# A VectorE block transpose of the identity added at the head of the attention phase's vector program

A Trainium2 kernel in raw Bass, reviewed for correctness before it was run.

## The reference

~~~python
import numpy as np
import jax
import jax.numpy as jnp
def _softmax(x, axis=-1):
    return jax.nn.softmax(x, axis=axis)
def _gelu(x):
    return jax.nn.gelu(x, approximate=True)
def _silu(x):
    return jax.nn.silu(x)
def _sigmoid(x):
    return jax.nn.sigmoid(x)
def _layernorm(x, axis=-1, eps=1e-05):
    m = jnp.mean(x, axis=axis, keepdims=True)
    v = jnp.var(x, axis=axis, keepdims=True)
    return (x - m) / jnp.sqrt(v + eps)
def _scatter_add(tgt, idx, src, axis=0):
    return tgt.at[idx].add(src)
def _segment_sum(src, seg, n):
    return jax.ops.segment_sum(src, seg, n)
kernel_name = 'mk_xattn_ffn_d1_seqx_r2_847cc9'
def setup_inputs(seed: int=0):
    np.random.seed(seed)
    _w = jnp.asarray
    def _rec_inputs():
        import jax
        import jax.numpy as jnp
        _rk = jax.random.key(seed)
        x = 0.0002417 + 0.9998 * jax.random.normal(jax.random.fold_in(_rk, 1), (8, 512, 512), jnp.float32)
        _lenS = 512 - jax.random.randint(jax.random.fold_in(_rk, 7), (8,), 0, max(1, 512 // 4) + 1, jnp.int32)
        _lenS2 = 512 - jax.random.randint(jax.random.fold_in(_rk, 8), (8,), 0, max(1, 512 // 4) + 1, jnp.int32)
        _ctx_1024P = jax.random.normal(jax.random.fold_in(_rk, 11), (8, 16, 512), jnp.float32)
        _ctx_1024c = jax.random.dirichlet(jax.random.fold_in(_rk, 511), 0.3 * jnp.ones((16,), jnp.float32), (8, 512))
        _ctx_1024t = jnp.einsum('bsk,bkd->bsd', _ctx_1024c, _ctx_1024P)
        _ctx_1024t = _ctx_1024t * jax.lax.rsqrt(jnp.mean(jnp.square(_ctx_1024t)) + 1e-12) * 0.953939
        ctx_1024 = -0.000125008 + 0.999885 * (_ctx_1024t + 0.3 * jax.random.normal(jax.random.fold_in(_rk, 611), (8, 512, 512), jnp.float32))
        _validS = jnp.arange(512)[None, :] < _lenS[:, None]
        _validS2 = jnp.arange(512)[None, :] < _lenS2[:, None]
        _causal = jnp.tril(jnp.ones((512, 512), dtype=bool))
        mask_BxSxS2_bk1 = jnp.broadcast_to(_validS2[:, None, :], (8, 512, 512))
        return (x, ctx_1024, mask_BxSxS2_bk1)
    x, ctx_1024, mask_BxSxS2_bk1 = _rec_inputs()
    def _L0_xattn_setup():
        import jax, jax.numpy as jnp
        import numpy as np
        NEG_INF = -1000000000.0
        key = jax.random.key(seed)
        kv, kk, kq, km, kw, kb = jax.random.split(key, 6)
        B, Lq, Lk, D = (8, 512, 2048, 512)
        v = jax.random.normal(kv, (B, Lk, D), dtype=jnp.float32)
        k = jax.random.normal(kk, (B, Lk, D), dtype=jnp.float32)
        q = jax.random.normal(kq, (B, Lq, D), dtype=jnp.float32)
        mask = jax.random.randint(km, (B, Lq, Lk), 0, 2) > 0
        W_merge = jax.random.normal(kw, (D, D), dtype=jnp.float32) / np.sqrt(D)
        b_merge = jax.random.normal(kb, (D,), dtype=jnp.float32) * 0.02
        return {'v': v, 'k': k, 'q': q, 'mask': mask, 'W_merge': W_merge, 'b_merge': b_merge}
    _L0_xattn_all = _L0_xattn_setup()
    _L0_xattn_in = {k: v for k, v in _L0_xattn_all.items() if k in ('W_merge', 'b_merge')}
    del _L0_xattn_all
    def _L0_ffn_setup():
        import jax, jax.numpy as jnp
        import numpy as np
        QMAX = 127.0
        def _ste_round(v):
            return v + jax.lax.stop_gradient(jnp.round(v) - v)
        def _act_fake_quant(x, clip_factor):
            scale = jax.nn.sigmoid(clip_factor) * jnp.max(jnp.abs(x)) / QMAX
            return jnp.clip(_ste_round(x / scale), -QMAX - 1.0, QMAX) * scale
        def _weight_fake_quant(w):
            scale = jnp.max(jnp.abs(w), axis=1, keepdims=True) / QMAX
            return jnp.clip(_ste_round(w / scale), -QMAX - 1.0, QMAX) * scale
        key = jax.random.key(seed)
        k1, k2, k3, k4 = jax.random.split(key, 4)
        B, S, H, I = (8, 4096, 512, 1408)
        return {'x': jax.random.normal(k1, (B, S, H), dtype=jnp.float32), 'clip_x': jnp.full((1,), 4.0, dtype=jnp.float32), 'clip_down': jnp.full((1,), 4.0, dtype=jnp.float32), 'w_gate': jax.random.normal(k2, (I, H), dtype=jnp.float32) * 0.02, 'w_up': jax.random.normal(k3, (I, H), dtype=jnp.float32) * 0.02, 'w_down': jax.random.normal(k4, (H, I), dtype=jnp.float32) * 0.02}
    _L0_ffn_all = _L0_ffn_setup()
    _L0_ffn_in = {k: v for k, v in _L0_ffn_all.items() if k in ('clip_x', 'clip_down', 'w_gate', 'w_up', 'w_down')}
    del _L0_ffn_all
    return {'x': x, 'ctx_1024': ctx_1024, 'mask_BxSxS2_bk1': mask_BxSxS2_bk1, 'L0_xattn_W_merge': _L0_xattn_in['W_merge'], 'L0_xattn_b_merge': _L0_xattn_in['b_merge'], 'L0_ffn_clip_x': _L0_ffn_in['clip_x'], 'L0_ffn_clip_down': _L0_ffn_in['clip_down'], 'L0_ffn_w_gate': _L0_ffn_in['w_gate'], 'L0_ffn_w_up': _L0_ffn_in['w_up'], 'L0_ffn_w_down': _L0_ffn_in['w_down']}
def reference(x, ctx_1024, mask_BxSxS2_bk1, L0_xattn_W_merge, L0_xattn_b_merge, L0_ffn_clip_x, L0_ffn_clip_down, L0_ffn_w_gate, L0_ffn_w_up, L0_ffn_w_down):
    import jax
    import jax.numpy as jnp
    def _L0_xattn_ref(v, k, q, mask, W_merge, b_merge):
        import jax, jax.numpy as jnp
        import numpy as np
        NEG_INF = -1000000000.0
        d_k = q.shape[-1]
        scale = 1.0 / jnp.sqrt(jnp.asarray(d_k, dtype=q.dtype))
        scores = jnp.einsum('bqd,bkd->bqk', q, k) * scale
        scores = jnp.where(mask, jnp.asarray(NEG_INF, dtype=scores.dtype), scores)
        att_map = jax.nn.softmax(scores, axis=-1)
        atted = jnp.einsum('bqk,bkd->bqd', att_map, v)
        atted = jnp.swapaxes(atted, -1, -2)
        return jnp.einsum('bdl,ol->bdo', atted, W_merge) + b_merge
    def _L0_ffn_ref(x, clip_x, clip_down, w_gate, w_up, w_down):
        import jax, jax.numpy as jnp
        import numpy as np
        QMAX = 127.0
        def _ste_round(v):
            return v + jax.lax.stop_gradient(jnp.round(v) - v)
        def _act_fake_quant(x, clip_factor):
            scale = jax.nn.sigmoid(clip_factor) * jnp.max(jnp.abs(x)) / QMAX
            return jnp.clip(_ste_round(x / scale), -QMAX - 1.0, QMAX) * scale
        def _weight_fake_quant(w):
            scale = jnp.max(jnp.abs(w), axis=1, keepdims=True) / QMAX
            return jnp.clip(_ste_round(w / scale), -QMAX - 1.0, QMAX) * scale
        xq = _act_fake_quant(x, clip_x[0])
        gate = jnp.einsum('bsh,ih->bsi', xq, _weight_fake_quant(w_gate))
        up = jnp.einsum('bsh,ih->bsi', xq, _weight_fake_quant(w_up))
        h = _act_fake_quant(jax.nn.silu(gate) * up, clip_down[0])
        return jnp.einsum('bsi,hi->bsh', h, _weight_fake_quant(w_down))
    x = x + _L0_xattn_ref(ctx_1024, ctx_1024, _layernorm(x, axis=-1), mask_BxSxS2_bk1, L0_xattn_W_merge, L0_xattn_b_merge)
    x = x + _L0_ffn_ref(_layernorm(x, axis=-1), L0_ffn_clip_x, L0_ffn_clip_down, L0_ffn_w_gate, L0_ffn_w_up, L0_ffn_w_down)
    return x
_drawn_inputs = setup_inputs
def setup_inputs(seed=0):
    import zlib
    import numpy as np
    out = dict(_drawn_inputs(seed))
    spreads = {}
    factors = {'L0_xattn_b_merge': 2.882}
    for name, (base, spread) in spreads.items():
        noise = np.random.default_rng([zlib.crc32(name.encode()), seed]).standard_normal(out[name].shape)
        drawn = base * np.exp(spread * noise) if base else spread * noise
        out[name] = jnp.asarray(drawn.astype(out[name].dtype))
    for name, factor in factors.items():
        out[name] = (out[name] * factor).astype(out[name].dtype)
    return out
~~~

## The kernel before

This version passed the check below.

Parts that the change does not touch are left out, as marked.

~~~python
from contextlib import ExitStack
import concourse.bass as bass
from concourse import mybir
F32 = mybir.dt.float32
F32R = mybir.dt.float32r
F16 = mybir.dt.float16
BF16 = mybir.dt.bfloat16
U8 = mybir.dt.uint8
I8 = mybir.dt.int8
ALU = mybir.AluOpType
ACT = mybir.ActivationFunctionType
AX_X = mybir.AxisListType.X
ALL_MAX = bass.bass_isa.ReduceOp.max
P = 128
LOWEST = -3.0e38
MASKED = -2.0 ** 100
ROUND = 12582912.0
QMAX = 127.0
EPS = 1e-5
def cross_attention_ffn(nc, x, context, mask, w_merge, b_merge, clip_x, clip_down,
                        w_gate, w_up, w_down, out):
    B, L, D = x.shape
    I = w_gate.shape[0]
    T = L // P
    NI = I // P
    SCALE = float(D) ** -0.5
# ... lines 27 to 31 left out
    x1_dram = nc.dram_tensor("x1_dram", (B, P, T * D), F32, kind="Internal").ap()
    h_dram = nc.dram_tensor("h_dram", (B, P, NI * L), F32, kind="Internal").ap()
    d_scale_dram = nc.dram_tensor("d_scale_dram", (T, P), F32, kind="Internal").ap()
    with ExitStack() as whole:
        def keep(name, shape, dt):
            return whole.enter_context(nc.sbuf_tensor(name, shape, dt))
        ident = keep("ident", [P, P], F32)
        ident16 = keep("ident16", [P, P], F16)
        gu_T = keep("gu_T", [P, 2, T, I], F16)
# ... lines 41 to 50 left out
        x_back = whole.enter_context(nc.semaphore("x_back"))
        x_free = [whole.enter_context(nc.semaphore(f"x_free{i}")) for i in range(3)]
        def attention():
            with ExitStack() as ctx:
                def sb(name, shape, dt):
                    return ctx.enter_context(nc.sbuf_tensor(name, shape, dt))
                def pb(name, shape, dt):
                    return ctx.enter_context(nc.psum_tensor(name, shape, dt))
                def sem(name):
                    return ctx.enter_context(nc.semaphore(name))
# ... lines 61 to 67 left out
                c_hi, c_lo = sb("c_hi", [P, T, D], F32R), sb("c_lo", [P, T, D], F32R)
                probs = [sb(f"probs{i}", [P, L], F32) for i in range(3)]
                p_hi, p_lo = sb("p_hi", [P, T, L], F32R), sb("p_lo", [P, T, L], F32R)
                g_hi, g_lo = sb("g_hi", [P, T, D], F32R), sb("g_lo", [P, T, D], F32R)
                wm_hi, wm_lo = sb("wm_hi", [P, T, D], F32R), sb("wm_lo", [P, T, D], F32R)
                bias = sb("bias", [P, D], F32)
                WCOLS = max(4 * D, 2 * D + I)
# ... lines 75 to 118 left out
                w_maxed, w_step, w_inved, w_rounded, w16, w_done = (
                    sem("w_maxed"), sem("w_step"), sem("w_inved"), sem("w_rounded"), sem("w16"),
                    sem("w_done"))
                clip_exp, clip_add, clip_rec, clip_made = (
                    sem("clip_exp"), sem("clip_add"), sem("clip_rec"), sem("clip_made"))
                warmed, far_half = sem("warmed"), sem("far_half")
                block = ctx.enter_context(nc.Block())
                Q1_AFTER = ((), (0, 1), (2,), (3,))
                FIRST_TURNS = (0, T, 1, 2, 3, T + 1, T + 2, T + 3)
# ... lines 128 to 133 left out
                FIRST_ROWS = ((0, 1), (1, 2), (2, T))
# ... lines 135 to 253 left out
                def _(gp):
# ... lines 255 to 284 left out
                    nc.gpsimd.memset(minus_half[:], -0.5).then_inc(consts, 1)
                    nc.gpsimd.memset(ident[:], 0.0).then_inc(consts, 1)
                    gp.wait_ge(consts, 2)
                    nc.gpsimd.affine_select(out=ident[:], in_=ident[:], compare_op=ALU.not_equal, fill=1.0,
                                            base=0, pattern=[[-1, P]], channel_multiplier=1).then_inc(consts, 1)
                    gp.wait_ge(consts, 3)
                    nc.gpsimd.tensor_copy(ident16[:], ident[:]).then_inc(consts, 1)
                    first_rstd(0)
                    first_rstd(1)
# ... lines 294 to 307 left out
                def _(act):
# ... lines 309 to 316 left out
                    def exps(n, t):
                        act.wait_ge(nmaxed, T * n + t + 1)
                        nc.scalar.activation(probs[t % 3][:], probs[t % 3][:], ACT.Exp, bias=nmax[:, t:t + 1],
                                             scale=SCALE, accum_out=rsum[:, t:t + 1]).then_inc(exped, 1)
                    def probs_hi(n, t):
                        act.wait_ge(rinved, T * n + t + 1)
                        if n and t == 0:
                            act.wait_ge(g_done, T * n)
                        nc.scalar.activation(p_hi[:, t, :], probs[t % 3][:], ACT.Copy,
                                             scale=rinv[:, t:t + 1]).then_inc(p_hid, 1)
                    def mixed_hi(n, k):
# ... lines 328 to 346 left out
                                act.wait_ge(c0_in[t], 16)
                        nc.scalar.activation(c_hi[:], cx[n % 2][:], ACT.Copy).then_inc(c_hid, 1)
                    def weights_round(n):
                        act.wait_ge(w_inved, through(n, parts))
                        if n:
                            act.wait_ge(w16, n)
                        for g in range(2):
                            for i in gu_tiles(n):
                                cols = gu_columns(n, g, i)
                                nc.scalar.activation(w8[:, cols], wst[:, cols], ACT.Copy,
                                                     scale=gu_inv[:, g, i:i + 1]).then_inc(w_rounded, 1)
                        if n % 2:
                            r, cols = down_tile(n), down_columns(n)
                            nc.scalar.activation(w8[:, cols], wst[:, cols], ACT.Copy,
                                                 scale=d_inv[:, r:r + 1]).then_inc(w_rounded, 1)
                    act.wait_ge(consts, 4)
                    nc.scalar.activation(expc[:, 0:1], minus_half[:, 0:1], ACT.Exp).then_inc(warmed, 1)
                    for g in FIRST_TURNS[:T + 1]:
                        transposed_hi(0, g)
                    norm1(0, 1)
                    transposed_hi(0, T + 1)
                    norm1(0, 2)
                    norm1(0, 3)
                    for n in range(B):
                        last, start = n == B - 1, n == 0
                        for t in range(T):
                            exps(n, t)
                            if start:
                                if t < 2:
                                    transposed_hi(0, T + 2 + t)
                                probs_hi(n, t)
                                for k in ((0,), (1,), (2, 3), ())[t]:
                                    merge_hi(k)
                            elif t:
                                probs_hi(n, t - 1)
                        if not start:
                            probs_hi(n, T - 1)
                        if not last:
                            for k in range(T):
                                transposed_hi(n + 1, k)
                                if not start:
                                    norm1(n + 1, k)
                        if start:
                            for t in range(T):
                                norm1(n + 1, t)
                        context_hi(n)
                        for k in range(T):
                            if start:
                                mixed_hi(n, k)
                                for g in Q1_AFTER[k]:
                                    transposed_hi(n + 1, T + g)
                            else:
                                if not last:
                                    transposed_hi(n + 1, T + k)
                                mixed_hi(n, k)
                        weights_round(n)
                        if start:
                            act.wait_ge(const_in, 48)
                            act.wait_ge(warmed, 1)
                            nc.scalar.activation(expc[:], clips[:], ACT.Exp, scale=-1.0).then_inc(clip_exp, 1)
                @block.vector
                def _(dve):
                    def transposed_lo(n, g):
                        dve.wait_ge(t_hi, turns(n, g))
                        hi, lo = (cT_hi, cT_lo) if g < T else (qT_hi, qT_lo)
                        r = slice(g % T * P, (g % T + 1) * P)
                        nc.vector.tensor_tensor(lo[:, :, r], turn_bank(n, g)[:].rearrange("p (h l) -> p h l", h=T),
                                                hi[:, :, r].bitcast(F32), ALU.subtract).then_inc(t_lo, 1)
                    def merge_lo(k):
                        dve.wait_ge(wm_hid, k + 1)
                        nc.vector.tensor_tensor(wm_lo[:, k, :], merge_bank(k)[:], wm_hi[:, k, :].bitcast(F32),
                                                ALU.subtract).then_inc(wm_ready, 1)
                    def first_stats(k):
                        a, b = FIRST_ROWS[k]
                        for t in range(a, b):
                            dve.wait_ge(x0_in[t], 16)
                            nc.vector.bn_stats(st1[:, t, :], xs[0][:, t, :]).then_inc(stat1, 1)
                        for t in range(a, b):
                            dve.wait_ge(stat1, t + 1)
                            nc.vector.bn_aggr(mv1[:, t, :], st1[:, t, :]).then_inc(mean1, 1)
                        dve.wait_ge(mean1, b)
                        nc.vector.tensor_scalar_add(ve1[:, a:b], mv1[:, a:b, 1], EPS).then_inc(var1, 1)
                    def first_bias(k):
                        a, b = FIRST_ROWS[k]
                        dve.wait_ge(rstd1_made, k + 1)
                        nc.vector.scalar_tensor_tensor(nmr1[:, a:b], mv1[:, a:b, 0], -1.0, rstd1[:, a:b], ALU.mult,
                                                       ALU.mult).then_inc(nmr1_made, 1)
                    def row_stats1(n, a, b):
                        if a == 0:
                            dve.wait_ge(x_in[n % 3], loads_of_x(n))
                        for t in range(a, b):
                            nc.vector.bn_stats(st1[:, t, :], xs[n % 3][:, t, :]).then_inc(stat1, 1)
                        if b < T:
                            return
                        dve.wait_ge(stat1, T * (n + 1))
                        for t in range(T):
                            nc.vector.bn_aggr(mv1[:, t, :], st1[:, t, :]).then_inc(mean1, 1)
                        dve.wait_ge(mean1, T * (n + 1))
                        nc.vector.tensor_scalar_add(ve1[:], mv1[:, :, 1], EPS).then_inc(var1, 1)
                    def row_bias1(n):
                        dve.wait_ge(rstd1_made, n + 3)
                        dve.wait_ge(q_ready, T * n)
                        nc.vector.scalar_tensor_tensor(nmr1[:], mv1[:, :, 0], -1.0, rstd1[:], ALU.mult,
                                                       ALU.mult).then_inc(nmr1_made, 1)
                    def mask_and_max(n, t):
                        dve.wait_ge(s_done, T * n + t + 1)
                        if n == 0 or t == 0:
                            dve.wait_ge(mneg_made, T + n if n else t + 1)
                        if t >= 3:
                            dve.wait_ge(p_ready, T * n + t - 2)
                        nc.vector.tensor_tensor_reduce(
                            out=probs[t % 3][:], in0=mm[t][:], in1=mneg[:, t, :], scale=1.0, scalar=LOWEST,
                            op0=ALU.add, op1=ALU.max, accum_out=rmax[:, t:t + 1]).then_inc(masked, 1)
                        dve.wait_ge(masked, T * n + t + 1)
                        nc.vector.tensor_scalar(nmax[:, t:t + 1], rmax[:, t:t + 1], -SCALE, None,
                                                ALU.mult).then_inc(nmaxed, 1)
                    def invert_sum(n, t):
                        dve.wait_ge(exped, T * n + t + 1)
                        nc.vector.reciprocal(rinv[:, t:t + 1], rsum[:, t:t + 1]).then_inc(rinved, 1)
                    def probs_lo(n, t):
                        dve.wait_ge(p_hid, T * n + t + 1)
                        nc.vector.scalar_tensor_tensor(p_lo[:, t, :], probs[t % 3][:], rinv[:, t:t + 1],
                                                       p_hi[:, t, :].bitcast(F32), ALU.mult,
                                                       ALU.subtract).then_inc(p_ready, 1)
                    def add_residual(m, k):
                        dve.wait_ge(o_done, T * m + k + 1)
                        dve.wait_ge(resid_ready, T * m + k + 1)
                        nc.vector.tensor_tensor_reduce(
                            out=xs[m % 3][:, k, :], in0=mm[k][:], in1=xs[m % 3][:, k, :], scale=1.0, scalar=LOWEST,
                            op0=ALU.add, op1=ALU.max, accum_out=ln2[:, m, 2 * T + k:2 * T + k + 1]).then_inc(x1_made, 1)
                    def row_stats2(m, k):
                        dve.wait_ge(x1_made, T * m + k + 1)
                        nc.vector.bn_stats(st2[:, k, :], xs[m % 3][:, k, :]).then_inc(stat2, 1)
                    def row_min2(m, k):
                        nc.vector.tensor_reduce(ln2[:, m, 3 * T + k:3 * T + k + 1], xs[m % 3][:, k, :], AX_X,
                                                ALU.min).then_inc(min2, 1)
                    def means(m):
                        return ln2[:, m, 0:2 * T].rearrange("p (t two) -> p t two", two=2)
                    def aggregate2(m, k):
                        dve.wait_ge(stat2, T * m + k + 1)
                        nc.vector.bn_aggr(ln2[:, m, 2 * k:2 * k + 2], st2[:, k, :]).then_inc(row2_made, 1)
                    def variances2(m):
                        dve.wait_ge(row2_made, T * (m + 1))
                        nc.vector.tensor_scalar_add(ve2[:, m, :], means(m)[:, :, 1], EPS).then_inc(var2, 1)
                    def mixed_lo(n, k):
                        dve.wait_ge(g_hid, T * n + k + 1)
                        nc.vector.tensor_tensor(g_lo[:, k, :], mm[k][:], g_hi[:, k, :].bitcast(F32),
                                                ALU.subtract).then_inc(g_ready, 1)
                    def weights_scale(n):
                        dve.wait_ge(w_in, through(n, w_loads))
                        tiles, before = gu_tiles(n), through(n - 1, parts)
                        if len(tiles):
                            some = slice(tiles[0], tiles[-1] + 1)
                            nc.vector.tensor_reduce(
                                gu_amax[:, :, some],
                                wst[:, 0:2 * len(tiles) * D].rearrange("p (g t d) -> p g t d", g=2, d=D),
                                AX_X, ALU.max, apply_absolute_value=True).then_inc(w_maxed, 1)
                        if n % 2:
                            r = down_tile(n)
                            nc.vector.tensor_reduce(d_amax[:, r:r + 1], wst[:, down_columns(n)], AX_X, ALU.max,
                                                    apply_absolute_value=True).then_inc(w_maxed, 1)
                        if len(tiles):
                            dve.wait_ge(w_maxed, before + 1)
                            nc.vector.tensor_scalar(gu_scale[:, :, some], gu_amax[:, :, some], 1.0 / QMAX, None,
                                                    ALU.mult).then_inc(w_step, 1)
                        if n % 2:
                            dve.wait_ge(w_maxed, through(n, parts))
                            nc.vector.tensor_scalar(d_step[:, r:r + 1], d_amax[:, r:r + 1], 1.0 / QMAX, None,
                                                    ALU.mult).then_inc(w_step, 1)
                        if len(tiles):
                            dve.wait_ge(w_step, before + 1)
                            nc.vector.reciprocal(gu_inv[:, :, some], gu_scale[:, :, some]).then_inc(w_inved, 1)
                        if n % 2:
                            dve.wait_ge(w_step, through(n, parts))
                            nc.vector.reciprocal(d_inv[:, r:r + 1], d_step[:, r:r + 1]).then_inc(w_inved, 1)
                    def weights16(n):
                        dve.wait_ge(w_rounded, through(n, rounds))
                        cols = slice(0, w_columns(n))
                        nc.vector.tensor_copy(wst16[:, cols], w8[:, cols]).then_inc(w16, 1)
                    def clip_factors():
                        dve.wait_ge(clip_exp, 1)
                        nc.vector.tensor_scalar_add(expc[:], expc[:], 1.0).then_inc(clip_add, 1)
                        dve.wait_ge(clip_add, 1)
                        nc.vector.reciprocal(sig127[:], expc[:]).then_inc(clip_rec, 1)
                        dve.wait_ge(clip_rec, 1)
                        nc.vector.tensor_scalar(sig127[:], sig127[:], 1.0 / QMAX, None, ALU.mult).then_inc(clip_made, 1)
                    def early_distances():
                        mean = ln2[:, 0:B - 1, 0:2 * T].rearrange("p b (t two) -> p b t two", two=2)[:, :, :, 0]
                        high, low = (a[:].rearrange("p (b t) -> p b t", t=T) for a in (far, far2))
                        dve.wait_ge(min2, T * (B - 1))
                        nc.vector.tensor_tensor(high, ln2[:, 0:B - 1, 2 * T:3 * T], mean, ALU.subtract).then_inc(far_half, 1)
                        nc.vector.tensor_tensor(low, mean, ln2[:, 0:B - 1, 3 * T:4 * T], ALU.subtract).then_inc(far_half, 1)
                        dve.wait_ge(far_half, 2)
                        nc.vector.tensor_tensor(far[:], far[:], far2[:], ALU.max).then_inc(far_half, 1)
                        dve.wait_ge(far_half, 3)
                        dve.wait_ge(rstd2_made, B - 1)
                        nc.vector.tensor_tensor(high, high, ln2[:, 0:B - 1, 4 * T:5 * T], ALU.mult).then_inc(far_half, 1)
                        dve.wait_ge(far_half, 4)
                        nc.vector.tensor_reduce(far_end[:, T:T + 1], far[:], AX_X, ALU.max).then_inc(far_half, 1)
                    dve.wait_ge(consts, 4)
                    first_stats(0)
                    first_bias(0)
                    dve.wait_ge(nmr1_made, 1)
                    nc.vector.tensor_scalar(qn[:, 0, :], xs[0][:, 0, :], rstd1[:, 0:1], nmr1[:, 0:1],
                                            ALU.mult, ALU.add).then_inc(q_ready, 1)
                    transposed_lo(0, 0)
                    transposed_lo(0, T)
                    first_stats(1)
                    for g in (1, 2, 3):
                        transposed_lo(0, g)
                    first_bias(1)
                    first_stats(2)
                    first_bias(2)
                    transposed_lo(0, T + 1)
                    for n in range(B):
                        last, start = n == B - 1, n == 0
                        if not start:
                            weights16(n - 1)
                        for t in range(T):
                            mask_and_max(n, t)
                            if start:
                                if t:
                                    probs_lo(n, t - 1)
                                    for k in ((0,), (1,), (2, 3))[t - 1]:
                                        merge_lo(k)
                                invert_sum(n, t)
                                if t < 2:
                                    transposed_lo(0, T + 2 + t)
                            elif t:
                                invert_sum(n, t - 1)
                                if t < 3 and not last:
                                    row_stats1(n + 1, 2 * t - 2, 2 * t)
                                probs_lo(n, t - 1)
                        if start:
                            probs_lo(n, T - 1)
                            row_stats1(n + 1, 0, T)
                            transposed_lo(n + 1, 0)
                            row_bias1(n + 1)
                            for k in range(1, T):
                                transposed_lo(n + 1, k)
                        else:
                            invert_sum(n, T - 1)
                            if not last:
                                row_bias1(n + 1)
                            probs_lo(n, T - 1)
                            for k in range(T):
                                if not last:
                                    transposed_lo(n + 1, k)
                                add_residual(n - 1, k)
                                row_stats2(n - 1, k)
                                row_min2(n - 1, k)
                        weights_scale(n)
                        for k in range(T):
                            if start:
                                mixed_lo(n, k)
                                for g in Q1_AFTER[k]:
                                    transposed_lo(n + 1, T + g)
                            else:
                                if not last:
                                    transposed_lo(n + 1, T + k)
                                mixed_lo(n, k)
                        if start:
                            clip_factors()
                        else:
                            for k in range(T):
                                aggregate2(n - 1, k)
                            variances2(n - 1)
                    weights16(B - 1)
                    early_distances()
                    for k in range(T):
                        add_residual(B - 1, k)
                        row_stats2(B - 1, k)
                        if k:
                            row_min2(B - 1, k - 1)
                            aggregate2(B - 1, k - 1)
                    aggregate2(B - 1, T - 1)
                    variances2(B - 1)
                    row_min2(B - 1, T - 1)
                    nc.vector.tensor_tensor(far_end[:, 0:T], ln2[:, B - 1, 2 * T:3 * T], means(B - 1)[:, :, 0],
                                            ALU.subtract).then_inc(far_half, 1)
                    dve.wait_ge(min2, T * B)
                    nc.vector.tensor_tensor(far_low[:], means(B - 1)[:, :, 0], ln2[:, B - 1, 3 * T:4 * T],
                                            ALU.subtract).then_inc(far_half, 1)
                    dve.wait_ge(far_half, 7)
                    nc.vector.tensor_tensor(far_end[:, 0:T], far_end[:, 0:T], far_low[:], ALU.max).then_inc(far_half, 1)
                @block.tensor
                def _(pe):
                    def transposes(n, g):
                        if g < T:
                            if n == 0:
                                pe.wait_ge(c0_in[g], 16)
                            else:
                                pe.wait_ge(c_in[n % 2], c_loaded(n))
                                if n == 1:
                                    pe.wait_ge(wm_ready, (0, T, 2, 3)[g])
                            src = cx[n % 2]
                        else:
                            pe.wait_ge(q_ready, T * n + g - T + 1)
                            if n:
                                pe.wait_ge(t_lo, turns(n, g - T))
                            elif g == 2 * T - 1:
                                pe.wait_ge(t_lo, turns(n, 0))
                            src = qn
                        for h in range(T):
                            last = nc.tensor.transpose(turn_bank(n, g)[:, h * P:(h + 1) * P],
                                                       src[:, g % T, h * P:(h + 1) * P], ident[:])
                        last.then_inc(t_done, 1)
                    def product(bank, a_hi, a_lo, b_hi, b_lo, m, done, split=None, before=0, turn=None):
                        cols = slice(m * P, (m + 1) * P)
                        for t in range(T):
                            if turn is not None and t == T // 2:
                                transposes(0, turn)
                            if m == 0 and split is not None:
                                pe.wait_ge(split, before + t + 1)
                            nc.tensor.matmul(bank[:], a_hi[:, t, cols], b_hi[:, t, :], start=t == 0, stop=False)
                            nc.tensor.matmul(bank[:], a_hi[:, t, cols], b_lo[:, t, :], start=False, stop=False)
                            last = nc.tensor.matmul(bank[:], a_lo[:, t, cols], b_hi[:, t, :], start=False,
                                                    stop=t == T - 1)
                        last.then_inc(done, 1)
                    def scores(n, k):
                        if n:
                            pe.wait_ge(g_ready, T * (n - 1) + k + 1)
                        pe.wait_ge(t_lo, max(turns(n, T + k), turns(n, T - 1)))
                        product(mm[k], qT_hi, qT_lo, cT_hi, cT_lo, k, s_done,
                                turn=T + k + 1 if n == 0 and k < T - 1 else None)
                    def merged(m, k):
                        if k == 0:
                            pe.wait_ge(c_ready, m + 1)
                        if m < B - 1:
                            pe.wait_ge(masked, T * (m + 1) + k + 1)
                        product(mm[k], c_hi, c_lo, g_hi, g_lo, k, o_done, g_ready, T * m)
                    def mixed(n, k):
                        if n:
                            pe.wait_ge(x1_made, T * (n - 1) + k + 1)
                        elif k == 0:
                            pe.wait_ge(wm_ready, T)
                        product(mm[k], p_hi, p_lo, wm_hi, wm_lo, k, g_done, p_ready, T * n)
                    def merge_transpose(k):
                        if k == 0:
                            pe.wait_ge(wm_in, 16)
                        elif k == T - 1:
                            pe.wait_ge(wm_ready, 1)
                        for o in range(T):
                            last = nc.tensor.transpose(merge_bank(k)[:, o * P:(o + 1) * P],
                                                       xs[2][:, o, k * P:(k + 1) * P], ident[:])
                        last.then_inc(wm_done, 1)
                    pe.wait_ge(consts, 4)
                    for g in FIRST_TURNS[:T + 1]:
                        transposes(0, g)
                    for n in range(B):
                        last, start = n == B - 1, n == 0
                        for k in range(T):
                            scores(n, k)
                            if start:
                                for g in ((0,), (1,), (2, 3), ())[k]:
                                    merge_transpose(g)
                        for k in range(T):
                            if not last:
                                transposes(n + 1, k)
                            if not start:
                                merged(n - 1, k)
                        for k in range(T):
                            if start:
                                mixed(n, k)
                                for g in Q1_AFTER[k]:
                                    transposes(n + 1, T + g)
                            else:
                                if not last:
                                    transposes(n + 1, T + k)
                                mixed(n, k)
                    for k in range(T):
                        merged(B - 1, k)
        def ffn():
            SLOTS = 5
            SPILL = B - SLOTS
            MAXED = ((0, 2, 4), (2, 4, 5), (4, 6, 7), (6, 8, 8), (8, NI - 1, NI - 1), (NI - 1, NI, NI - 1))
            NM = len(MAXED)
            PIECES = ((0, 1), (1, 3), (3, 6), (6, NI))
            NP = len(PIECES)
            with ExitStack() as ctx:
                def sb(name, shape, dt):
                    return ctx.enter_context(nc.sbuf_tensor(name, shape, dt))
                def pb(name, shape, dt):
                    return ctx.enter_context(nc.psum_tensor(name, shape, dt))
                def sem(name):
                    return ctx.enter_context(nc.semaphore(name))
                hid = sb("hid", [P, SLOTS + 1, NI * L], F32)
                scratch = hid[:, SLOTS, :].bitcast(F16)
                xi = scratch[:, 0:T * D].rearrange("p (t d) -> p t d", t=T)
                xT = [scratch[:, (1 + i) * T * D:(2 + i) * T * D].rearrange("p (h l) -> p h l", h=T) for i in range(2)]
                silu = [scratch[:, 3 * T * D + 2 * i * L:3 * T * D + 2 * (i + 1) * L].bitcast(F32) for i in range(3)]
                hq = [gu_T[:, i].rearrange("p h i -> p (h i)").rearrange("p (i l) -> p i l", l=L) for i in range(2)]
                xr = [xq, x1]
                SILU_AT = [i % 2 for i in range(NI - 1)] + [(NI - 1) % 2 if NI % 2 == 0 else 2]
                y8 = sb("y8", [P, T, D], I8)
                h8 = sb("h8", [P, NI, L], I8)
                rest = hid[:, SLOTS, :]
                ring = [xq, x1, *(rest[:, i * T * D:(i + 1) * T * D].rearrange("p (t d) -> p t d", t=T) for i in range(2))]
                yd = rest[:, 2 * T * D:2 * T * D + 3 * D].rearrange("p (t d) -> p t d", t=3)
                done0 = sb("done0", [P, 1], F32)
                q_mul = sb("q_mul", [P, B * T], F32)
# ... lines 748 to 1005 left out
                def _(pe):
# ... lines 1007 to 1032 left out
                    pe.wait_ge(top_made, 1)
                    nc.tensor.transpose(tp[0][0:1, 0:P], tops[:], ident[:]).then_inc(top_turned, 1)
                    pe.wait_ge(top_spread, 1)
                    nc.tensor.transpose(tp[1][:, 0:1], top_row[:], ident[0:1, 0:1]).then_inc(top_back, 1)
                    turn(0, 0)
                    def step(b, p):
# ... lines 1039 to 1064 left out
_INS = ['x', 'ctx_1024', 'mask_BxSxS2_bk1', 'L0_xattn_W_merge', 'L0_xattn_b_merge', 'L0_ffn_clip_x',
        'L0_ffn_clip_down', 'L0_ffn_w_gate', 'L0_ffn_w_up', 'L0_ffn_w_down']
_OUTS = [((8, 512, 512), 'float32')]
def kernel(**inputs):
# ... lines 1069 to 1074 left out
    for name in _INS:
        a = _np.ascontiguousarray(inputs[name])
        arrays[f"in_{name}_dram"] = a
        args.append(nc.dram_tensor(f"in_{name}_dram", a.shape, _mybir.dt.from_np(a.dtype), kind="ExternalInput").ap())
    for i, (shape, dtype) in enumerate(_OUTS):
        dt = _mybir.dt.from_np(_np.dtype(dtype))
        args.append(nc.dram_tensor(f"out_{i}_dram", shape, dt, kind="ExternalOutput").ap())
# ... lines 1082 to 1086 left out
~~~

## The change

The change issues one VectorE transpose at the start of the vector stream, as soon as the constants are ready. It reads the fp32 identity and writes the first 128 columns of `probs[2]`, which is idle until the third score tile of batch 0. Completion is counted on `clip_made`, an existing semaphore of the attention phase. The rest of the schedule and the arithmetic stay the same, because `mask_and_max` later overwrites `probs[2]` in full.

~~~diff
--- before.py
+++ after.py
@@ -543,8 +543,9 @@
                         nc.vector.tensor_tensor(high, high, ln2[:, 0:B - 1, 4 * T:5 * T], ALU.mult).then_inc(far_half, 1)
                         dve.wait_ge(far_half, 4)
                         nc.vector.tensor_reduce(far_end[:, T:T + 1], far[:], AX_X, ALU.max).then_inc(far_half, 1)
                     dve.wait_ge(consts, 4)
+                    nc.vector.transpose(probs[2][:, 0:P], ident[:]).then_inc(clip_made, 1)
                     first_stats(0)
                     first_bias(0)
                     dve.wait_ge(nmr1_made, 1)
                     nc.vector.tensor_scalar(qn[:, 0, :], xs[0][:, 0, :], rstd1[:, 0:1], nmr1[:, 0:1],
~~~

## The check

The check is the build for the chip, then a run in the instruction-level simulator with its race detector on. The run must end, and the outputs must be finite and agree with the reference within bounds. The ways it can end:

A. it passes
B. a data race: two accesses to the same memory (SBUF, PSUM or DRAM) that nothing orders, a PSUM bank conflict among them
C. a semaphore race: a wait that different increments can meet, or an increment or clear that is not ordered with a wait and can change what the wait sees
D. deadlock or hang: instructions wait on each other for ever, whether the build finds the cycle, the simulator stops, or the run times out
E. NaN or inf turns up in an output or on the way
F. wrong values: finite, but they differ from the reference by more than the check allows
G. a read of memory that was never written or still holds another tile's data, or an access out of bounds
H. the build refuses the kernel: no space, an operand or instruction that the hardware rules do not allow, or a check of the builder such as low-precision accumulation
I. the chip stops the program with an error

## The review, before the run

The change is one instruction: `nc.vector.transpose(probs[2][:, 0:P], ident[:]).then_inc(clip_made, 1)`.

**Source operand.** GpSimd builds `ident` with a memset and an `affine_select`, each counted on `consts`. The vector stream has passed `dve.wait_ge(consts, 4)`, and the `affine_select` is the third increment. No shown line writes `ident` afterwards, and PE only reads it. Safe.

**Shape and dtype.** Source and destination are both [128, 128] fp32 in SBUF, starting at partition 0. The Trainium skill's VectorE page gives this transpose as independent 32×32 blocks, and 128 is a multiple of 32. Blocks of an identity transpose to themselves. The page times only bf16, so a builder refusal of fp32 remains a small risk.

**Values.** `mask_and_max(0, 2)` writes all of `probs[2][:]` before `exps(0, 2)` reads it. If the writes land in order, nothing of the transpose survives. There is no numeric effect, NaN or uninitialised read.

**Semaphore counts.** `clip_made` now ends at 2: one from the transpose and one from the last line of `clip_factors`. `clip_factors` itself waits on `clip_exp`, `clip_add` and `clip_rec`, never on `clip_made`. No shown line waits on `clip_made`. A wait for 1 in the omitted code would pass too early and read `sig127` before it exists. The semaphore is local to `attention()`, and no count that is waited on moves. The added instruction waits on nothing new, so no deadlock appears.

**Destination ordering, the place that deserves the least trust.** `probs[2]` now has two VectorE writers in batch 0:

- The transpose writes columns 0 to 127.
- `mask_and_max(0, 2)` then writes `out=probs[t % 3][:]` with t = 2.

The waits before the second write include `s_done` ≥ 3, `mneg_made` ≥ 3 and, in earlier trips, `masked`. The `if t >= 3` guard skips the `p_ready` wait at t = 2. None of these waits consumes the transpose's own completion, which goes only to `clip_made`. The two overlapping writes are therefore ordered only by their place in the vector queue.

The question is whether queue order counts. The skill's VectorE page says the drain between VectorE instructions does not make a same-engine read-after-write safe without a semaphore. That measurement covers a read after a write, so it does not settle a write after a write.

The passing kernel suggests that each non-PE hazard needs its own completion:

- ScalarE writes `expc[:, 0:1]` at the start with `then_inc(warmed, 1)`. Much later it runs `act.wait_ge(warmed, 1)` just before overwriting `expc[:]`. That wait serves a same-engine write-after-write only, although many later ScalarE completions have already been observed indirectly.
- `early_distances` waits `min2`, although VectorE has already waited on `row2_made` increments from VectorE instructions issued after those `row_min2` calls.
- VectorE and ScalarE loops increment on every instruction and keep awkward totals such as `through(n, rounds)`. Only PE uses `last.then_inc`.

The opposing case is that a detector might let a later VectorE completion imply an earlier one. Then the bn_stats increment and `dve.wait_ge(stat1, t + 1)` in `first_stats(0)` would cover the transpose, and the kernel would pass. The `warmed` and `min2` waits would be superfluous under that rule, so the stricter rule is more likely.

**Other accesses to `probs[2]`.** The ScalarE Exp, `probs_hi` and `probs_lo` all come after `mask_and_max(0, 2)` through `nmaxed`, `exped` and `p_hid`. Those chains are unchanged. No PSUM bank is touched.

A repair would be a wait for `clip_made` ≥ 1 on VectorE before `mask_and_max(0, 2)`, or a scratch tensor that nothing else writes.

Chances: A 27%, B 54%, C 5%, D 1%, E 1%, F 1%, G 1%, H 9%, I 1%.

Forecast: B

## The result

The version passed the check.

## An earlier try

An earlier version of this change failed with a data race:

~~~text
RaceCondition: Single-core race (core 0)
READ(far2) without proper synchronization with prior op WRITE(far2) which is DVE instruction #539, but this READ is only synchronized with DVE instructions through #538.
Prior Instruction I-1840 : DVE TensorTensor out=[dt.float32@far2_set:[[28, 128], [1, 28]]] in=[dt.float32@ln2_set:[[160, 128], [20, 7], [2, 4]], dt.float32@ln2_set+12:[[160, 128], [20, 7], [1, 4]]] op=AluOpType.subtract  update:S[far_half]++1
Current Instruction I-1842 : DVE TensorTensor wait:S[far_half]>=2 out=[dt.float32@far_set:[[28, 128], [1, 28]]] in=[dt.float32@far_set:[[28, 128], [1, 28]], dt.float32@far2_set:[[28, 128], [1, 28]]] op=AluOpType.max  update:S[far_half]++1
~~~

From that version to this one:

~~~diff
--- before.py
+++ after.py
@@ -538,19 +538,19 @@
                         nc.vector.tensor_tensor(low, mean, ln2[:, 0:B - 1, 3 * T:4 * T], ALU.subtract).then_inc(far_half, 1)
                         dve.wait_ge(far_half, 2)
                         nc.vector.tensor_tensor(far[:], far[:], far2[:], ALU.max).then_inc(far_half, 1)
                         dve.wait_ge(far_half, 3)
                         dve.wait_ge(rstd2_made, B - 1)
                         nc.vector.tensor_tensor(high, high, ln2[:, 0:B - 1, 4 * T:5 * T], ALU.mult).then_inc(far_half, 1)
                         dve.wait_ge(far_half, 4)
                         nc.vector.tensor_reduce(far_end[:, T:T + 1], far[:], AX_X, ALU.max).then_inc(far_half, 1)
                     dve.wait_ge(consts, 4)
-                    nc.vector.transpose(probs[2][:, 0:P], ident[:]).then_inc(far_half, 1)
+                    nc.vector.transpose(probs[2][:, 0:P], ident[:]).then_inc(clip_made, 1)
                     first_stats(0)
                     first_bias(0)
                     dve.wait_ge(nmr1_made, 1)
                     nc.vector.tensor_scalar(qn[:, 0, :], xs[0][:, 0, :], rstd1[:, 0:1], nmr1[:, 0:1],
                                             ALU.mult, ALU.add).then_inc(q_ready, 1)
                     transposed_lo(0, 0)
                     transposed_lo(0, T)
                     first_stats(1)
                     for g in (1, 2, 3):
~~~

## Why

The two places at risk are the second writer of `probs[2]` and the counter on which the new instruction counts. The earlier try bears on both.

**The counter.** `early_distances` numbers its steps on `far_half`, all from VectorE. The subtract into `high` makes it 1 and the subtract into `low` makes it 2. `dve.wait_ge(far_half, 2)` then guards the max that reads `far` and `far2`.

In the earlier try the transpose also incremented `far_half`, at the head of the stream. The transpose made 1 and `high` made 2, so the wait could be met before `low`, the writer of `far2`, had completed. The tool names that pair: WRITE(far2) is DVE instruction #539, and the read is synchronized only through #538.

The later waits would have been one short too. The waits for 3 and 4 would have been met one instruction early. The wait for 7 would have been met by the subtract into `far_end[:, 0:T]`, before the one into `far_low`. No report on those later waits is printed; the one race printed is the pair on `far2`.

With `clip_made` the `far_half` steps fit again:
- high 1, low 2, max 3, multiply 4, reduce 5;
- the two closing subtracts 6 and 7.

`clip_made` itself goes from one increment to two, both from VectorE. No printed line waits on it. `clip_factors` orders its own steps by `clip_exp`, `clip_add` and `clip_rec`. A waiter for 1 would have repeated the earlier fault on `sig127`; none is printed, and the run raised no error.

**The two writes of `probs[2]`.** The transpose writes columns 0 to 127. `mask_and_max(0, 2)` writes the whole tensor. The transpose's own increment is not waited on between them, yet VectorE waits on later VectorE instructions:
- In `first_stats(0)`, `FIRST_ROWS[0]` is (0, 1), so `dve.wait_ge(stat1, t + 1)` is a wait for 1. A `bn_stats` that follows the transpose in the same stream supplies it.
- In `mask_and_max(0, 1)`, `dve.wait_ge(masked, T * n + t + 1)` is a wait for 2. The `tensor_tensor_reduce` of that call supplies it. This comes before the trip t = 2 writes `probs[2]`.

The tool text speaks of being synchronized "with DVE instructions through #538". That wording suggests one position per engine, so that having seen a later VectorE completion covers every earlier VectorE instruction. By that rule the transpose is covered well before trip t = 2.

The earlier try also had the same transpose with the same destination. Its printed report names a pair near the end of the vector stream, and no report on `probs[2]` is printed.

**Readers and values.** `exps(0, 2)` waits for `nmaxed` of 3. That increment follows `dve.wait_ge(masked, 3)`, so the full overwrite has landed. No printed line reads anything of the transpose. `ident` is complete at `consts` 4, as `dve.wait_ge(consts, 4)` requires.

**Not settled.** The runs do not tell whether the detector checks same-engine write-after-write pairs by this rule or not at all; either gives a pass. A version with no VectorE wait between the two writes was not run. The left-out lines could hold a waiter on `clip_made` that happened to do no harm.

## On a chip

The Trainium skill's PSUM page calls the VectorE queue strict FIFO and says that engine-attached updates fire on completion, so the wait for `masked` of 2 should place the transpose before the overwrite on a chip as well. Its VectorE page measures missing same-engine ordering only for reads after writes and times the block transpose only in bf16. How an fp32 transpose behaves on the chip rests on nothing shown.

## The review in hindsight

The forecast was B and the version passed. The review found the right pair and even wrote down the chain that closes it: "the bn_stats increment and `dve.wait_ge(stat1, t + 1)` in `first_stats(0)` would cover the transpose".

It then rejected that chain with "so the stricter rule is more likely". That step assumed that a wait which looks superfluous reveals what the detector demands. A redundant wait in passing code shows only that the author added it. The `min2` example is weak: the later `dve.wait_ge(min2, T * B)` is needed, because `row_min2(B - 1, T - 1)` is issued after `variances2(B - 1)`. The earlier wait may simply follow the same habit.

The review listed `masked` among the waits and wrote "None of these waits consumes the transpose's own completion". That is true, but it does not follow that the writes are "ordered only by their place in the vector queue". Counting `masked` gives a wait for 2, met by a later instruction of the same in-order queue, before the second write. That was visible before any run. The detector's rule was not printed then; the earlier try's message points to it without settling it.

The account of `clip_made` was right.

## What to carry to other kernels

When an instruction is added to a counted stream, recount every wait on the semaphore it increments: one extra early increment can let a later wait pass one instruction too soon, as the wait for 2 in the `far_half` try showed. For two accesses by compute instructions on one in-order engine, look for any wait between them on an increment attached to a compute instruction of that engine at or after the first access. This detector's wording suggests that such a wait covers the engine's earlier compute instructions too, even when it is not on the first access's own semaphore. For a chip, check separately that the later instruction's completion implies that the first access has landed. Do not infer a checker's rule from waits that look redundant.
